# A change to a kernel

A Trainium2 kernel in Tile for eight cores. Each change is traced through the code before it is run; then its result is given, and at the end why.

## The inputs

From the reference program:

~~~python
kernel_name = 'mk_decoder_postln_d1_seqx_r4_ad560f'
~~~

The reference program's inputs, by name, type and shape, before any split over the cores:

~~~text
x: bfloat16 [8, 256, 512]
fside_S2_0: bfloat16 [256]
ctx_2048: bfloat16 [8, 256, 512]
L0_attn_w_qkv: bfloat16 [1536, 512]
L0_attn_w_proj: bfloat16 [512, 512]
L0_xattn_k: bfloat16 [32, 512]
L0_ffn_gate: bfloat16 [8, 512]
L0_ffn_expert_bias: bfloat16 [8]
L0_ffn_w1: bfloat16 [8, 256, 512]
L0_ffn_w2: bfloat16 [8, 512, 256]
L0_ffn_w3: bfloat16 [8, 256, 512]
L0_ffn_shared_w1: bfloat16 [256, 512]
L0_ffn_shared_w2: bfloat16 [512, 256]
L0_ffn_shared_w3: bfloat16 [256, 512]
~~~

## The kernel

This version passes the check below.

~~~python
import numpy as np
import ml_dtypes
import concourse.bass as bass
import concourse.tile as tile
from concourse import mybir
from concourse.replica_groups import get_cc_xor_peer_info
F32 = mybir.dt.float32
BF = mybir.dt.bfloat16
F16 = mybir.dt.float16
I16 = mybir.dt.int16
ALU = mybir.AluOpType
ACTF = mybir.ActivationFunctionType
AX = mybir.AxisListType
ALL8 = ("core_a", "core_b", "hbm")
SCALE = 32 ** (-0.5)
NEG = -9e15
def input_shard_spec():
    return {
        "x": (ALL8, None, None),
        "ctx_2048": (ALL8, None, None),
        "L0_attn_w_qkv": (("core_a", "core_b"), "hbm"),
        "L0_attn_w_proj": (("core_a", "core_b"), "hbm"),
        "L0_ffn_w1": (ALL8, None, None),
        "L0_ffn_w2": (ALL8, None, None),
        "L0_ffn_w3": (ALL8, None, None),
        "L0_ffn_shared_w1": (ALL8, None),
        "L0_ffn_shared_w2": (ALL8, None),
        "L0_ffn_shared_w3": (ALL8, None),
    }
def _consts():
    p = np.arange(128)
    ident = np.eye(128, dtype=np.float32)
    tri = np.where(p[None, :] > p[:, None], NEG, 0.0)
    triT = np.where(p[:, None] > p[None, :], NEG, 0.0)
    bd = (p[:, None] // 8 == p[None, :] // 8).astype(np.float32)
    return np.concatenate([ident, tri, triT, bd], 1).astype(ml_dtypes.bfloat16)
def bc(ap, axis, n):
    ap = ap.unsqueeze(axis)
    sh = list(ap.shape)
    sh[axis] = n
    return ap.to_broadcast(sh)
def flip(ap):
    a = [list(d) for d in ap.ap]
    st, n = a[-1]
    a[-1] = [-st, n]
    return bass.AP(tensor=ap.tensor, offset=ap.offset + st * (n - 1), ap=a)
def kernel(tc, ins, outs):
    nc = tc.nc
    V, S, T, G, SY = nc.vector, nc.scalar, nc.tensor, nc.gpsimd, nc.sync
    out = outs[0]
    RG = [list(range(8))]
    def mm(o, l, r, start=True, stop=True, **kw):
        return T.matmul(o, l, r, start=start, stop=stop, **kw)
    cdram = nc.inline_tensor(_consts(), name="cst")
    kpad = nc.dram_tensor("kpad", [32, 640], BF)
    with (
        tc.sbuf_pool(name="cp", bufs=1) as cp,
        tc.sbuf_pool(name="wk", bufs=2) as wk,
        tc.psum_pool(name="ps", bufs=2) as ps,
    ):
        body = tc.block(name="body", schedule_with_timeline_sim=True)
        body.__enter__()
        def pst(shape, dt, tag, bufs):
            return ps.tile(shape, dt, name=tag, tag=tag, bufs=bufs)
        def tp(shape, dt):
            return pst(shape, dt, "tp", 2)[:]
        def bank(shape, g):
            return pst(shape, F32, f"mm{g}", 2)
        def acc(shape):
            return pst(shape, F32, "acc", 2)
        x_sb = cp.tile([128, 2, 512], BF, name="x_sb")
        c_sb = cp.tile([128, 2, 512], BF, name="c_sb")
        cst = cp.tile([128, 512], BF, name="cst")
        xsrc = ins["x"][0].rearrange("(t p) f -> p t f", p=128)
        wn = cp.tile([128, 4, 256], BF, name="wn")
        S.dma_start(out=wn[:, 0:3, :], in_=ins["L0_attn_w_qkv"][:, :].rearrange("(b p) c -> p b c", p=128))
        SY.dma_start(out=cst[:, 0:128], in_=cdram[:, 0:128])
        SY.dma_start(out=wn[:, 3, :], in_=ins["L0_attn_w_proj"][:, :])
        SY.dma_start(out=x_sb[:], in_=xsrc)
        SY.dma_start(out=cst[:, 128:512], in_=cdram[:, 128:512])
        ident = cst[:, 0:128]
        m_rm = cst[:, 128:256]
        m_tm = cst[:, 256:384]
        bdm = cst[:, 384:512]
        sx0 = wk.tile([128, 1024], BF, name="sx0", tag="r1", bufs=2)
        sx1 = wk.tile([128, 1024], BF, name="sx1", tag="y", bufs=2)
        kz = sx0[0:32, 0:640]
        def w2k(shape, dt, name):
            return cp.tile(shape, dt, name=name, tag="w2k", bufs=4)
        w1n = w2k([128, 2, 512], BF, "w1n")
        w3n = w2k([128, 2, 512], BF, "w3n")
        w2n = w2k([128, 4, 256], BF, "w2n")
        s1n = sx1[0:32, 0:512]
        s3n = sx1[0:32, 512:1024]
        s2n = sx0[0:64, 640:896]
        g_n = wk.tile([8, 512], BF, name="g_n", bufs=1)
        ebb = cp.tile([128, 8], BF, name="ebb")
        fsb = cp.tile([128, 2], BF, name="fsb")
        SY.dma_start(out=w1n[:], in_=ins["L0_ffn_w1"][0].rearrange("(b p) c -> p b c", p=128))
        SY.dma_start(out=kz[:, 128:640], in_=ins["L0_xattn_k"][:, :])
        def load_w32(after):
            for w in (w3n, w2n):
                G.tensor_copy(w[0:1, 0, 0:1], after)
            SY.dma_start(out=w3n[:], in_=ins["L0_ffn_w3"][0].rearrange("(b p) c -> p b c", p=128))
            SY.dma_start(out=w2n[:], in_=ins["L0_ffn_w2"][0].rearrange("(b p) c -> p b c", p=128))
        def load_rest():
            for w in (c_sb[:, 0, :], s1n, s3n, s2n, g_n[:], ebb[:], fsb[:]):
                S.copy(w[0:1, 0:1], ew[0][0:1, 0, 0:1])
            SY.dma_start(out=s1n, in_=ins["L0_ffn_shared_w1"][:, :])
            SY.dma_start(out=s3n, in_=ins["L0_ffn_shared_w3"][:, :])
            SY.dma_start(out=s2n, in_=ins["L0_ffn_shared_w2"][:, :])
            SY.dma_start(out=c_sb[:], in_=ins["ctx_2048"][0].rearrange("(t p) f -> p t f", p=128))
            SY.dma_start(out=g_n[:], in_=ins["L0_ffn_gate"][:, :])
            SY.dma_start(out=ebb[:], in_=ins["L0_ffn_expert_bias"].rearrange("(o e) -> o e", o=1).to_broadcast([128, 8]))
            with nc.allow_non_contiguous_dma(reason="tiny"):
                SY.dma_start(out=fsb[:], in_=ins["fside_S2_0"].rearrange("(t p) -> p t", p=128))
        strip = cp.tile([128, 32, 512], BF, name="strip")
        def pad_k(after):
            S.activation(kz[:, 0:128], after[0:32], ACTF.Copy, scale=0.0)
            SY.dma_start(out=kpad[:, :], in_=kz)
        def load_strips():
            for j in range(4):
                src = bass.AP(tensor=kpad, offset=1 + j * 8 * 640, ap=[[1, 128], [640, 8], [1, 512]])
                SY.dma_start(out=strip[:, j * 8:(j + 1) * 8, :], in_=src)
        ones = cp.tile([128, 128], BF, name="ones")
        G.memset(ones[:], 1.0)
        id16 = cp.tile([128, 128], F16, name="id16")
        G.tensor_copy(id16[:], ident)
        mhalf = cp.tile([128, 1], F32, name="mhalf")
        G.memset(mhalf[:], -0.5)
        nmTs = []
        for i in range(3):
            n_ = cp.tile([128, 128], BF, name=f"nmT{i}")
            G.memset(n_[:], 0.0)
            nmTs.append(n_)
        Vt = cp.tile([128, 2, 16, 33], F16, name="Vt")
        G.memset(Vt[:, :, :, 32:33], 1.0)
        def act_max(*jobs):
            for x in jobs:
                am = wk.tile([128, 1], F32, name="am")
                V.tensor_reduce(am[:], x[0], axis=AX.X, op=ALU.max, apply_absolute_value=True)
                x.append(am)
        def act_scale(*jobs):
            for x in jobs:
                rs = wk.tile([128, 1], F32, name="rs")
                V.tensor_scalar(rs[:], x[2][:], 1e-5, 1.0 / 127.0, op0=ALU.max, op1=ALU.mult)
                x.append(rs)
            for x in jobs:
                inv = wk.tile([128, 1], F32, name="inv")
                V.reciprocal(inv[:], x[3][:])
                x.append(inv)
        def act_round(*jobs):
            for x in jobs:
                qi = wk.tile([128, 512], I16, name="qi")
                V.tensor_scalar(qi[:], x[0], x[4][:], 127.0, op0=ALU.mult, op1=ALU.min)
                V.tensor_scalar(x[1], qi[:], -128.0, x[3][:], op0=ALU.max, op1=ALU.mult)
        def act_quant(src, dst):
            x = [src, dst]
            act_max(x)
            act_scale(x)
            act_round(x)
        def transpose4(src_of, dst, dt, idt, eng):
            pt = tp([128, 4, 128], dt)
            for k in range(4):
                T.transpose(pt[:, k, :], src_of(k), idt)
            if eng is S:
                S.copy(dst, pt)
            else:
                eng.tensor_copy(dst, pt)
        xqT = cp.tile([128, 4, 256], F16, name="xqT", tag="xT")
        xqs = [wk.tile([128, 512], F16, name="xq") for _ in range(2)]
        xps = {}
        def x_trans(t):
            xps[t] = tp([128, 4, 128], F16)
            for k in range(4):
                T.transpose(xps[t][:, k, :], xqs[t][:, k * 128:(k + 1) * 128], id16[:])
        def x_evac(t, eng):
            eng.tensor_copy(xqT[:, :, t * 128:(t + 1) * 128], xps[t])
        swm = cp.tile([128, 2], F32, name="swm")
        sws = cp.tile([128, 2], F32, name="sws")
        tot = cp.tile([128, 2], F32, name="tot")
        asum = cp.tile([128, 3], F32, name="asum")
        asums = cp.tile([128, 8, 3], F32, name="asums")
        ez = cp.tile([128, 4096], BF, name="ez", tag="z")
        aj = ez[:, 0:512].rearrange("p (a f) -> p a f", a=2)
        ones32 = cp.tile([128, 128], F32, name="ones32")
        G.memset(ones32[:], 1.0)
        wm = ez[:, 512:1280].rearrange("p (k f) -> p k f", k=2)
        wmp = ez[:, 1280:1536].rearrange("p (k f) -> p k f", k=2)
        wis = [ez[:, 1536 + i * 384:1920 + i * 384].bitcast(I16) for i in range(3)]
        ew = [cp.tile([128, 8, 384], BF, name="ewA", tag="A8", bufs=2), cp.tile([128, 8, 384], BF, name="ewB", tag="bigB")]
        ewP = cp.tile([128, 8, 256], BF, name="ewP")
        def exchange(*jobs):
            with tc.collective(replica_groups=RG, shared_outs=[d for d, _ in jobs], sems=len(jobs)) as cc:
                incs = [cc.remote_dma_broadcast_einops(d, s_, remote_sem=sem, repeat="R p f -> S p R f") for (d, s_), sem in zip(jobs, cc.sems)]
                for (d, _), sem, inc in zip(jobs, cc.sems, incs):
                    cc.wait_inc(sem, inc, acquire=[d])
        mine_t = cp.tile([128, 4096], BF, name="mine", tag="A8", bufs=2)
        mine = mine_t[:, 0:3456]
        def expert_d():
            for hb in range(2):
                dst = mine[:, 2048 + hb * 512:2048 + (hb + 1) * 512].rearrange("p (k c) -> p k c", k=4)
                transpose4(lambda k: w2n[:, k, hb * 128:(hb + 1) * 128], dst, BF, ident, S)
        def expert_up(wsrc, wi_, hbs=(0, 1)):
            dst = mine[:, wi_ * 1024:(wi_ + 1) * 1024].rearrange("p (k h) -> p k h", k=4)
            for hb in hbs:
                transpose4(lambda k: wsrc[:, hb, k * 128:(k + 1) * 128], dst[:, :, hb * 128:(hb + 1) * 128], BF, ident, S)
        early = tc.manual_schedule(engines={mybir.EngineType.PE, mybir.EngineType.DVE, mybir.EngineType.Activation})
        early.__enter__()
        V.tensor_reduce(asum[:, 0:1], wn[:, 0:2, :], axis=AX.XY, op=ALU.add, apply_absolute_value=True)
        S.activation(aj[:, 0, :], wn[:, 2, :], ACTF.Abs, accum_out=asum[:, 1:2])
        S.activation(aj[:, 1, :], wn[:, 3, :], ACTF.Abs, accum_out=asum[:, 2:3])
        exchange((asums[:], asum[:]))
        load_w32(asum[0:1, 2:3])
        wt = pst([128, 2, 4, 128], BF, "acc", 2)
        for kk in range(2):
            for b in range(4):
                T.transpose(wt[:, kk, b, :], wn[:, b, kk * 128:(kk + 1) * 128], ident)
        axs = [[x_sb[:, t, :], xqs[t][:]] for t in range(2)]
        act_max(*axs)
        wb = bank([128, 512], 1)
        def warm(n):
            for _ in range(n):
                mm(wb[:], ident, x_sb[:, 0, :])
        warm(2)
        pts = acc([128, 8, 3])
        mm(pts[:], ones32[:], asums[:])
        def w_scale(g, src):
            V.tensor_reduce(tot[:, g:g + 1], src, axis=AX.XY, op=ALU.add)
            V.tensor_scalar(swm[:, g:g + 1], tot[:, g:g + 1], 1.0 / ((1536 if g == 0 else 512) * 512), 1e-5, op0=ALU.mult, op1=ALU.max)
            V.reciprocal(sws[:, g:g + 1], swm[:, g:g + 1])
        def quant_1(dst, src, wi, si, eng):
            if eng is S:
                S.activation(wi, src, ACTF.Copy, scale=sws[:, si:si + 1])
            else:
                V.tensor_scalar(wi, src, sws[:, si:si + 1], 1.0, op0=ALU.mult, op1=ALU.min)
        def quant_2(dst, src, wi):
            V.tensor_scalar(dst, wi, -1.0, 1.0, op0=ALU.max, op1=ALU.min)
        act_scale(*axs)
        def wj(kk):
            return wm[:, kk, :], wt[:, kk, 0:3, :].rearrange("p b f -> p (b f)"), wis[kk]
        expert_up(w1n, 0, (0,))
        warm(2)
        w_scale(0, pts[:, :, 0:2])
        quant_1(*wj(0), 0, V)
        quant_1(*wj(1), 0, S)
        expert_up(w1n, 0, (1,))
        quant_2(*wj(0))
        quant_2(*wj(1))
        act_round(axs[0])
        expert_up(w3n, 1, (0,))
        warm(2)
        x_trans(0)
        act_round(axs[1])
        x_evac(0, V)
        x_trans(1)
        x_evac(1, V)
        expert_up(w3n, 1, (1,))
        wjp = (wmp, wt[:, :, 3, :], wis[2][:, 0:256].rearrange("p (k f) -> p k f", k=2))
        w_scale(1, pts[:, :, 2:3])
        quant_1(*wjp, 1, S)
        quant_2(*wjp)
        exchange((ew[0][:], wm[:, 0, :]), (ew[1][:], wm[:, 1, :]), (ewP[:], ez[:, 1280:1536]))
        pad_k(ew[0][:, 0, 0:128])
        load_rest()
        load_strips()
        bigA = cp.tile([128, 4096], F16, name="bigA", tag="bigA")
        qkT = bigA[:, 0:2048].rearrange("p (b n) -> p b n", b=8)
        PT0 = bigA[:, 2048:4096].rearrange("p (r a n) -> p r a n", r=4, a=1)
        PTs = [PT0, None]
        pqs = {}
        for kk in range(2):
            for n, pr in enumerate((0, 2, 1, 3)):
                if kk == 0:
                    pqs[pr] = bank([128, 2, 256], n % 2)
                for b2 in range(2):
                    o = pr * 2 + b2
                    for hb in range(2):
                        mm(pqs[pr][:, b2, :], ew[kk][:, o // 3 * 2 + hb, o % 3 * 128:o % 3 * 128 + 128], xqT[:, hb * 2 + kk, :],
                           start=(kk == 0 and b2 == 0 and hb == 0), stop=(kk == 1 and hb == 1), skip_group_check=True)
                if kk == 1:
                    if n % 2:
                        V.tensor_scalar(qkT[:, pr * 2:pr * 2 + 2, :], pqs[pr][:], swm[:, 0:1], None, op0=ALU.mult)
                    else:
                        S.activation(qkT[:, pr * 2:pr * 2 + 2, :], pqs[pr][:], ACTF.Copy, scale=swm[:, 0:1])
        def v_proj(t):
            if True:
                pv = acc([128, 512])
                for k in range(4):
                    kk, hb = k // 2, k % 2
                    l = xqT[:, hb * 2 + kk, t * 128:(t + 1) * 128]
                    mm(pv[:, 0:128], l, ew[kk][:, 4 + hb, 256:384], start=(k == 0), stop=(k == 3), skip_group_check=True)
                    mm(pv[:, 128:512], l, ew[kk][:, 6 + hb, :], start=False, stop=(k == 3), skip_group_check=True)
                S.activation(Vt[:, t, :, 0:32], pv[:].rearrange("p (h d) -> p h d", h=16), ACTF.Copy, scale=swm[:, 0:1])
        v_proj(0)
        expert_d()
        v_proj(1)
        early.__exit__(None, None, None)
        def expert_down():
            pt = tp([128, 384], BF)
            for k in range(4):
                T.transpose(pt[:, k * 32:(k + 1) * 32], s1n[:, k * 128:(k + 1) * 128], ident[0:32, 0:32])
                T.transpose(pt[:, 128 + k * 32:128 + (k + 1) * 32], s3n[:, k * 128:(k + 1) * 128], ident[0:32, 0:32])
            for hb in range(2):
                T.transpose(pt[:, 256 + hb * 64:256 + (hb + 1) * 64], s2n[:, hb * 128:(hb + 1) * 128], ident[0:64, 0:64])
            S.copy(mine[:, 3072:3456], pt)
        every = cp.tile([128, 8, 3456], BF, name="every")
        def all_gather_weights():
            with tc.collective(replica_groups=RG, shared_outs=[every[:]], sems=1) as cc:
                (recv,) = cc.sems
                inc = cc.remote_dma_broadcast_einops(every[:], mine, remote_sem=recv, repeat="R p f -> S p R f")
                cc.wait_inc(recv, inc, acquire=[every[:]])
        gT = cp.tile([128, 4, 8], BF, name="gT")
        def gate_trans():
            pt = tp([128, 4, 8], BF)
            for k in range(4):
                T.transpose(pt[:, k, :], g_n[:, k * 128:(k + 1) * 128], ident[0:8, 0:8])
            S.copy(gT[:], pt)
        cT = cp.tile([128, 2, 4, 128], BF, name="cT")
        c2x = cp.tile([128, 2, 64, 8, 8], BF, name="c2x")
        BD = cp.tile([128, 2, 128], F16, name="BD")
        fs32 = cp.tile([128, 2], F32, name="fs32")
        def ctx_prep(t):
            transpose4(lambda k: c_sb[:, t, k * 128:(k + 1) * 128], cT[:, t, :, :], BF, ident, S)
            cTf = wk.tile([128, 4, 128], BF, name="cTf", bufs=1)
            cfl = wk.tile([128, 512], BF, name="cfl", tag="pxc", bufs=1)
            G.tensor_copy(flip(cfl[:]), c_sb[:, t, :])
            transpose4(lambda k: cfl[:, (3 - k) * 128:(4 - k) * 128], cTf[:], BF, ident, S)
            for m in range(4):
                G.tensor_copy(c2x[:, t, m * 16:(m + 1) * 16].rearrange("p a j i -> p (a j) i"), bc(cTf[:, m, :], 2, 8))
        def layernorm(y, h_out, f_out):
            st = wk.tile([128, 6], F32, name="st")
            V.bn_stats(st[:], y)
            mv = wk.tile([128, 2], F32, name="mv")
            V.bn_aggr(mv[:], st[:])
            ve = wk.tile([128, 1], F32, name="ve")
            V.tensor_scalar(ve[:], mv[:, 1:2], 1e-5, None, op0=ALU.add)
            rstd = wk.tile([128, 1], F32, name="rstd")
            G.tensor_tensor(rstd[:], ve[:], mhalf[:], op=ALU.pow)
            V.tensor_scalar(h_out, y, mv[:, 0:1], rstd[:], op0=ALU.subtract, op1=ALU.mult)
            if f_out is not None:
                nb = wk.tile([128, 1], F32, name="nb")
                V.scalar_tensor_tensor(nb[:], mv[:, 0:1], -1.0, rstd[:], op0=ALU.mult, op1=ALU.mult)
                S.activation(f_out, y, ACTF.Identity, scale=rstd[:], bias=nb[:])
        x1 = cp.tile([128, 2, 512], F32, name="x1")
        x1h = cp.tile([128, 2, 512], F16, name="x1h")
        nms, red = {}, {}
        def wave(kind, shape):
            return pst(shape, F32, kind, 2)
        def scores(t, half, kinds=("mm0", "mm0", "mm1", "mm1")):
            mt = t + 1
            nb = 4 // mt
            nm = wk.tile([128, 4 * nb], BF, name=f"nm{t}")
            nms[t, half] = nm
            srs = [wave(kinds[r], [128, nb, mt, 128]) for r in range(4)]
            for r2 in (0, 2):
                for r in (r2, r2 + 1):
                    mm(srs[r][:, :, t, :], ident, bc(m_rm, 1, nb), start=True, stop=False, skip_group_check=True)
                for bi in range(nb):
                    b = half * nb + bi
                    for mb in range(mt):
                        for r in (r2, r2 + 1):
                            mm(srs[r][:, bi, mb, :],
                           qkT[32 * r:32 * r + 32, b, t * 128:(t + 1) * 128],
                           qkT[32 * r:32 * r + 32, 4 + b, mb * 128:(mb + 1) * 128],
                           start=False, stop=True, skip_group_check=True)
            red[t, half] = srs
        def score_max(t, half):
            nb = 4 // (t + 1)
            nm, srs = nms[t, half], red[t, half]
            for r in range(4):
                V.tensor_reduce(nm[:].rearrange("p (b r) -> p r b", r=4)[:, r, :], srs[r][:].rearrange("p b a m -> p b (a m)"), axis=AX.X, op=ALU.max, negate=True)
        def maxT(t, half):
            nb = 4 // (t + 1)
            pn = tp([4 * nb, 128], BF)
            T.transpose(pn, nms[t, half][:], ident)
            nt = nmTs[0] if t == 0 else nmTs[1 + half]
            (S.copy if t == 0 else V.tensor_copy)(nt[0:4 * nb, :], pn)
        def expo(t, half, kinds=("mm0", "mm0", "mm1", "mm1")):
            mt = t + 1
            nb = 4 // mt
            nt = nmTs[0] if t == 0 else nmTs[1 + half]
            srs = [wave(kinds[r], [128, nb, mt, 128]) for r in range(4)]
            for r2 in (0, 2):
                for r in (r2, r2 + 1):
                    mm(srs[r][:, :, t, :], ident, bc(m_tm, 1, nb), start=True, stop=False, skip_group_check=True)
                    for bi in range(nb):
                        hl = 4 * bi + r
                        mm(srs[r][:, bi], ident[:, hl:hl + 1].to_broadcast([128, 128]), bc(nt[:], 1, mt), start=False, stop=False, skip_group_check=True)
                for bi in range(nb):
                    b = half * nb + bi
                    for mb in range(mt):
                        for r in (r2, r2 + 1):
                            mm(srs[r][:, bi, mb, :],
                           qkT[32 * r:32 * r + 32, 4 + b, mb * 128:(mb + 1) * 128],
                           qkT[32 * r:32 * r + 32, b, t * 128:(t + 1) * 128],
                           start=False, stop=True, skip_group_check=True)
            for r in range(4):
                S.activation(PTs[t][:, r, half, :], srs[r][:].rearrange("p b a m -> p (b a m)"), ACTF.Exp, scale=SCALE)
        def pv_half(t, hh, att):
            mt = t + 1
            po = pst([128, 8, 33], F32, "tp" if t == 0 else "acc", 2)
            for hl in range(8):
                h = hh * 8 + hl
                b, r = h // 4, h % 4
                for mb in range(mt):
                    if t == 0:
                        l = PTs[0][:, r, 0, b * 128:(b + 1) * 128]
                    else:
                        o = ((b % 2) * 2 + mb) * 128
                        l = PTs[1][:, r, b // 2, o:o + 128]
                    mm(po[:, hl, :], l, Vt[:, mb, h, :], start=(mb == 0), stop=(mb == mt - 1))
            ri = wk.tile([128, 8], F32, name="ri")
            V.reciprocal(ri[:], po[:, :, 32])
            V.tensor_tensor(att[:, hh * 8:(hh + 1) * 8, :], po[:, :, 0:32], bc(ri[:], 2, 32), op=ALU.mult)
        def attn_out(t, att):
            oq = wk.tile([128, 512], F16, name="xq")
            act_quant(att[:].rearrange("p h d -> p (h d)"), oq[:])
            oqT = wk.tile([128, 4, 128], F16, name="oqT", bufs=1)
            transpose4(lambda k: oq[:, k * 128:(k + 1) * 128], oqT[:], F16, id16[:], V)
            pp = acc([128, 512])
            for k in range(4):
                mm(pp[:], oqT[:, k, :], ewP[:].rearrange("p (g h) f -> p h g f", h=2)[:, k // 2, :, k % 2 * 128:k % 2 * 128 + 128], start=(k == 0), stop=(k == 3))
            y = wk.tile([128, 512], F32, name="y", tag="y", bufs=2)
            V.scalar_tensor_tensor(y[:], pp[:], swm[:, 1:2], x_sb[:, t, :], op0=ALU.mult, op1=ALU.add)
            layernorm(y[:], flip(x1h[:, t, :]), x1[:, t, :])
        def new_att():
            return wk.tile([128, 16, 32], F32, name="att", bufs=1)
        shw = []
        def gather_shared():
            for w in range(2):
                sw_ = w2k([128, 4, 256], BF, f"shw{w}")
                G.tensor_copy(sw_[:].rearrange("p k (r c) -> p k r c", r=8),
                              every[:, :, 3072 + w * 128:3200 + w * 128].rearrange("p r (k c) -> p k r c", k=4))
                shw.append(sw_)
        vTs = {}
        r1s = {}
        def xpre(t):
            vT = wk.tile([128, 4, 128], F16, name="vT")
            vTs[t] = vT
            transpose4(lambda k: x1h[:, t, (3 - k) * 128:(4 - k) * 128], vT[:], F16, id16[:], S)
        def skip_diag():
            G.tensor_copy(fs32[:], fsb[:])
            for t in range(2):
                S.activation(BD[:, t, :], bdm, ACTF.Copy, scale=fs32[:, t:t + 1])
        def skip(t):
            pxc = wk.tile([128, 512], F16, name="pxc", tag="pxc", bufs=1)
            G.tensor_tensor(pxc[:], x1[:, t, :], c_sb[:, t, :], op=ALU.mult)
            psk = tp([128, 512], F32)
            mm(psk, BD[:, t, :], pxc[:])
            r1 = wk.tile([128, 512], F32, name="r1", tag="r1", bufs=2)
            r1s[t] = r1
            V.tensor_tensor(r1[:], psk, c_sb[:, t, :], op=ALU.mult)
            G.tensor_tensor(r1[:], r1[:], x1[:, t, :], op=ALU.add)
        kvs, zs = {}, {}
        def xattn(t, q):
            vT = vTs[t]
            if q == 0:
                kvs[t] = cp.tile([128, 2, 4, 8, 8, 8], F16, name="kv", tag="A8", bufs=2)
                zs[t] = cp.tile([128, 4, 16, 64], F16, name="z", tag="z", bufs=1)
            kv, z = kvs[t], zs[t]
            for mb in range(4):
                V.tensor_tensor(
                    kv[:, q, mb],
                    bc(vT[:, mb, q * 64:(q + 1) * 64].rearrange("p (h i) -> p h i", i=8), 2, 8),
                    c2x[:, t, mb * 16 + q * 8:mb * 16 + q * 8 + 8], op=ALU.mult)
            ysb = cp.tile([128, 4, 8, 64], F16, name="ysb", tag="B4", bufs=2)
            for g in range(4):
                Y = bank([128, 2, 4, 64], 0)
                for hh in range(2):
                    hl = g * 2 + hh
                    for d in range(4):
                        mm(Y[:, hh, d:4, :], strip[:, t * 16 + q * 8 + hl, 128 * d:128 * (d + 1)],
                           kv[:, q, 0:4 - d, hl].rearrange("p m j i -> p m (j i)"), start=(d == 0), stop=(d == 3), skip_group_check=True)
                S.copy(ysb[:, :, g * 2:g * 2 + 2, :].rearrange("p l h c -> p h l c"), Y[:])
            for lb in range(4):
                V.tensor_tensor(
                    z[:, lb, q * 8:(q + 1) * 8].rearrange("p h (j i) -> p h j i", i=8),
                    ysb[:, lb].rearrange("p h (j i) -> p h j i", i=8),
                    bc(cT_x(t, lb, q), 2, 8), op=ALU.mult)
        def xout(t):
            z = zs[t]
            xo = acc([128, 512])
            for lb in range(4):
                zz = z[:, lb].rearrange("p h (j i) -> p (h j) i", i=8)
                for i in range(8):
                    mm(xo[:, lb * 128:(lb + 1) * 128], zz[:, :, i], id16[:], start=(i == 0), stop=(i == 7))
            y = wk.tile([128, 512], F32, name="y", tag="y", bufs=2)
            V.tensor_tensor(y[:], xo[:], r1s[t][:], op=ALU.add)
            layernorm(y[:], x1h[:, t, :], None)
        def cT_x(t, lb, q):
            return cT[:, t, lb, q * 64:(q + 1) * 64].rearrange("p (h i) -> p h i", i=8)
        x2T = cp.tile([128, 4, 256], F16, name="x2T", tag="xT")
        ring = {}
        def gate(t):
            transpose4(lambda k: x1h[:, t, k * 128:(k + 1) * 128], x2T[:, :, t * 128:(t + 1) * 128], F16, id16[:], S)
            sbc = w2k([128, 8, 128], F16, f"sbc{t}")
            pg = bank([128, 8], 1)
            for k in range(4):
                mm(pg[:], x2T[:, k, t * 128:(t + 1) * 128], gT[:, k, :], start=(k == 0), stop=(k == 3))
            th = wk.tile([128, 8], F32, name="th")
            S.activation(th[:], pg[:], ACTF.Tanh, scale=0.5)
            sc = wk.tile([128, 8], F32, name="sc")
            V.tensor_scalar(sc[:], th[:], 0.5, 0.5, op0=ALU.mult, op1=ALU.add)
            sb = wk.tile([128, 8], F32, name="sb")
            V.tensor_tensor(sb[:], sc[:], ebb[:], op=ALU.add)
            m8 = wk.tile([128, 8], F32, name="m8")
            V.max(m8[:], sb[:])
            sg = wk.tile([128, 8], F16, name="sg")
            V.scalar_tensor_tensor(sg[:], sb[:], m8[:, 1:2], sc[:], op0=ALU.is_ge, op1=ALU.mult)
            for q in range(2):
                pb = bank([128, 4, 128], 1)
                for e4 in range(4):
                    e = q * 4 + e4
                    mm(pb[:, e4, :], sg[:, e:e + 1].to_broadcast([128, 128]), id16[:])
                S.copy(sbc[:, q * 4:q * 4 + 4, :], pb[:])
            return sbc
        def moe(t, sbc, mid=None):
            om = acc([128, 512])
            mm(om[:], id16[:], x1h[:, t, :], start=True, stop=False)
            steps = [8] + list(range(8))
            hs = {}
            def slot(m, name, base, size, cnt):
                i = ring.get(name, 0)
                ring[name] = i + 1
                return m[:, base + (i % cnt) * size:base + (i % cnt + 1) * size]
            def up(e):
                xt = x2T[:, :, t * 128:(t + 1) * 128]
                if e == 8:
                    rhs = xt
                    l1 = lambda k, hb: shw[0][:, k, hb * 128:hb * 128 + 128]
                    l3 = lambda k, hb: shw[1][:, k, hb * 128:hb * 128 + 128]
                else:
                    rhs = slot(mA, "xs", 0, 512, 5).rearrange("p (k n) -> p k n", k=4)
                    V.tensor_tensor(rhs, xt, bc(sbc[:, e, :], 1, 4), op=ALU.mult)
                    l1 = lambda k, hb: every[:, e, k * 256 + hb * 128:k * 256 + hb * 128 + 128]
                    l3 = lambda k, hb: every[:, e, 1024 + k * 256 + hb * 128:1024 + k * 256 + hb * 128 + 128]
                hp = bank([128, 4, 128], 1)
                for n, l in ((0, l1), (2, l3)):
                    for hb in range(2):
                        for k in range(4):
                            mm(hp[:, n + hb, :], l(k, hb), rhs[:, k, :], start=(k == 0), stop=(k == 3))
                sil = slot(mA, "sil", 2560, 512, 3).bitcast(F32).rearrange("p (a n) -> p a n", a=2)
                S.activation(sil, hp[:, 0:2, :], ACTF.Silu)
                h = slot(mB, "h", 0, 256, 6).bitcast(BF).rearrange("p (a n) -> p a n", a=2)
                V.tensor_tensor(h, hp[:, 2:4, :], sil, op=ALU.mult)
                hs[e] = h
            def down(e, first, last):
                for hb in range(2):
                    if e == 8:
                        r = every[:, :, 3328 + hb * 64:3328 + (hb + 1) * 64]
                    else:
                        r = every[:, e, 2048 + hb * 512:2048 + (hb + 1) * 512]
                    mm(om[:], hs[e][:, hb, :], r, start=(first and hb == 0), stop=(last and hb == 1))
            D = 2
            for n, e in enumerate(steps):
                if n == 6 and mid is not None:
                    mid()
                up(e)
                if n >= D:
                    down(steps[n - D], False, False)
            for n in range(D):
                down(steps[9 - D + n], False, n == D - 1)
            layernorm(om[:], yo[:, t, :], None)
        def gather(t):
            res = cp.tile([128, 8, 512], BF, name="res", tag="A8", bufs=2)
            with tc.collective(replica_groups=RG, shared_outs=[res[:]], sems=1) as cc:
                (recv,) = cc.sems
                inc = cc.remote_dma_broadcast_einops(res[:], yo[:, t, :], remote_sem=recv, repeat="R p f -> S p R f")
                cc.wait_inc(recv, inc, acquire=[res[:]])
            SY.dma_start(out=out[:, t * 128:(t + 1) * 128, :].rearrange("b p f -> p b f"), in_=res[:])
        yo = cp.tile([128, 2, 512], BF, name="yo")
        def last_res():
            res = cp.tile([128, 8, 512], BF, name="res", tag="A8", bufs=2)
            G.memset(res[:], 0.0)
            return res
        def gather_last(t, res):
            with tc.collective(replica_groups=RG, shared_outs=[res[:]], sems=1) as cc:
                (recv,) = cc.sems
                for arm in tc.SwitchCoreId([mybir.EngineType.Pool], n=512):
                    rank = arm.logical % 8
                    peer = get_cc_xor_peer_info(arm.logical, rank, node_id_4=arm.node_id_4)
                    cc.remote_dma(res[:, rank, :], yo[:, t, :], remote_sem=recv, pid=peer.peer_pid,
                                  routing_id=peer.peer_routing_id, dma_engine_mask=peer.peer_dma_mask)
                    if rank == 0:
                        inc = sum(bin(get_cc_xor_peer_info(arm.logical + r, r, node_id_4=arm.node_id_4).peer_dma_mask).count("1") for r in range(8))
                        cc.wait_inc(recv, inc, acquire=[res[:]])
            SY.dma_start(out=out[:, t * 128:(t + 1) * 128, :].rearrange("b p f -> p b f"), in_=res[:])
        yo = cp.tile([128, 2, 512], BF, name="yo")
        scores(0, 0)
        score_max(0, 0)
        maxT(0, 0)
        scores(1, 0)
        score_max(1, 0)
        expo(0, 0, ("acc", "acc", "mm0", "mm0"))
        maxT(1, 0)
        scores(1, 1, ("mm1", "mm1", "acc", "acc"))
        score_max(1, 1)
        att = new_att()
        pv_half(0, 0, att)
        pv_half(0, 1, att)
        bigB = cp.tile([128, 4096], F16, name="bigB", tag="bigB")
        PTs[1] = bigB[:].rearrange("p (r a n) -> p r a n", r=4, a=2)
        expo(1, 0)
        maxT(1, 1)
        attn_out(0, att)
        ctx_prep(0)
        expo(1, 1)
        expert_down()
        gate_trans()
        ctx_prep(1)
        skip_diag()
        all_gather_weights()
        xpre(0)
        att = new_att()
        pv_half(1, 0, att)
        pv_half(1, 1, att)
        attn_out(1, att)
        xattn(0, 0)
        skip(0)
        xpre(1)
        xattn(0, 1)
        xout(0)
        gather_shared()
        sb0 = gate(0)
        xattn(1, 0)
        skip(1)
        xattn(1, 1)
        xout(1)
        mA = cp.tile([128, 4096], F16, name="moeA", tag="bigA")
        mB = cp.tile([128, 4096], F16, name="moeB", tag="bigB")
        sbs = {}
        def gate1():
            sbs[1] = gate(1)
        moe(0, sb0, gate1)
        gather(0)
        res1 = last_res()
        moe(1, sbs[1])
        body.__exit__(None, None, None)
        gather_last(1, res1)
~~~

## The check

Each version is built for the chip and then run in the instruction-level simulator with its race detector on. The run must end, and the outputs must be finite and agree with the reference within bounds. A version can fail by a data race, a semaphore race, a deadlock, NaN or inf, wrong values, a read of memory that it has not written, or a refusal by the build. The simulator fills memory that was never written with NaN and refuses most reads of bytes that still belong to an earlier tile. Tile gives a tile its slot at its first write; tiles of one tag take their slots in the order in which the code first writes them, while other ready work may be reordered; a deadlock over slots is found when the kernel is built. The race detector takes semaphore waits and drains, with what follows from them, as order. Queue order serves between TensorE's matmuls and transposes, except in the row-tile case below; on another engine it does not order a compute instruction's write after an earlier compute instruction's read, whatever the distance. It also counts as data races, when nothing orders them, two engines on one PSUM bank and 32-partition quadrant, reads included; two matmuls from different row tiles of one tiling mode into one bank and quadrant; and two Pool instructions in which different Q7 cores both read or both write the same 16 partitions, the cores being counted from each operand's start partition. A wait on an engine's compute instruction covers its earlier compute instructions. Most reads of SBUF or PSUM bytes last written under another tensor's name are refused, padding included.

## Change 1, to the kernel above

~~~diff
--- before.py
+++ after.py
@@ -293,8 +293,6 @@
                     mm(pv[:, 128:512], l, ew[kk][:, 6 + hb, :], start=False, stop=(k == 3), skip_group_check=True)
                 S.activation(Vt[:, t, :, 0:32], pv[:].rearrange("p (h d) -> p h d", h=16), ACTF.Copy, scale=swm[:, 0:1])
         v_proj(0)
-        expert_d()
-        v_proj(1)
         early.__exit__(None, None, None)
         def expert_down():
             pt = tp([128, 384], BF)
@@ -333,9 +331,9 @@
             V.bn_stats(st[:], y)
             mv = wk.tile([128, 2], F32, name="mv")
             V.bn_aggr(mv[:], st[:])
+            rstd = wk.tile([128, 1], F32, name="rstd")
             ve = wk.tile([128, 1], F32, name="ve")
             V.tensor_scalar(ve[:], mv[:, 1:2], 1e-5, None, op0=ALU.add)
-            rstd = wk.tile([128, 1], F32, name="rstd")
             G.tensor_tensor(rstd[:], ve[:], mhalf[:], op=ALU.pow)
             V.tensor_scalar(h_out, y, mv[:, 0:1], rstd[:], op0=ALU.subtract, op1=ALU.mult)
             if f_out is not None:
@@ -438,7 +436,7 @@
         def xpre(t):
             vT = wk.tile([128, 4, 128], F16, name="vT")
             vTs[t] = vT
-            transpose4(lambda k: x1h[:, t, (3 - k) * 128:(4 - k) * 128], vT[:], F16, id16[:], S)
+            transpose4(lambda k: x1h[:, t, (3 - k) * 128:(4 - k) * 128], vT[:], F16, id16[:], V)
         def skip_diag():
             G.tensor_copy(fs32[:], fsb[:])
             for t in range(2):
@@ -473,11 +471,11 @@
                         mm(Y[:, hh, d:4, :], strip[:, t * 16 + q * 8 + hl, 128 * d:128 * (d + 1)],
                            kv[:, q, 0:4 - d, hl].rearrange("p m j i -> p m (j i)"), start=(d == 0), stop=(d == 3), skip_group_check=True)
                 S.copy(ysb[:, :, g * 2:g * 2 + 2, :].rearrange("p l h c -> p h l c"), Y[:])
-            for lb in range(4):
+                hs_ = slice(g * 2, g * 2 + 2)
                 V.tensor_tensor(
-                    z[:, lb, q * 8:(q + 1) * 8].rearrange("p h (j i) -> p h j i", i=8),
-                    ysb[:, lb].rearrange("p h (j i) -> p h j i", i=8),
-                    bc(cT_x(t, lb, q), 2, 8), op=ALU.mult)
+                    z[:, :, q * 8 + g * 2:q * 8 + g * 2 + 2].rearrange("p l h (j i) -> p l h j i", i=8),
+                    ysb[:, :, hs_].rearrange("p l h (j i) -> p l h j i", i=8),
+                    bc(cT[:, t, :, q * 64 + g * 16:q * 64 + g * 16 + 16].rearrange("p l (h i) -> p l h i", i=8), 3, 8), op=ALU.mult)
         def xout(t):
             z = zs[t]
             xo = acc([128, 512])
@@ -554,7 +552,7 @@
                     mm(om[:], hs[e][:, hb, :], r, start=(first and hb == 0), stop=(last and hb == 1))
             D = 2
             for n, e in enumerate(steps):
-                if n == 6 and mid is not None:
+                if n == 4 and mid is not None:
                     mid()
                 up(e)
                 if n >= D:
@@ -589,13 +587,16 @@
         yo = cp.tile([128, 2, 512], BF, name="yo")
         scores(0, 0)
         score_max(0, 0)
+        scores(1, 0)
         maxT(0, 0)
-        scores(1, 0)
         score_max(1, 0)
+        v_proj(1)
+        ctx_prep(0)
         expo(0, 0, ("acc", "acc", "mm0", "mm0"))
         maxT(1, 0)
         scores(1, 1, ("mm1", "mm1", "acc", "acc"))
         score_max(1, 1)
+        ctx_prep(1)
         att = new_att()
         pv_half(0, 0, att)
         pv_half(0, 1, att)
@@ -604,17 +605,16 @@
         expo(1, 0)
         maxT(1, 1)
         attn_out(0, att)
-        ctx_prep(0)
         expo(1, 1)
-        expert_down()
-        gate_trans()
-        ctx_prep(1)
-        skip_diag()
-        all_gather_weights()
         xpre(0)
         att = new_att()
         pv_half(1, 0, att)
         pv_half(1, 1, att)
+        expert_d()
+        expert_down()
+        gate_trans()
+        skip_diag()
+        all_gather_weights()
         attn_out(1, att)
         xattn(0, 0)
         skip(0)
~~~

### Trace

1. The diff, hunk by hunk.
 - `expert_d()` and `v_proj(1)` leave the manual schedule: `mine`, `w2n`, tags tp and acc, `Vt`, `ew`.
 - `rstd` is created before `ve`: two small wk tags.
 - `xpre` evacuates with V rather than S: tp PSUM into `vT`.
 - The final multiply of `xattn` moves into the `g` loop: `z`, `ysb`, `cT`, with new five-dimensional views.
 - `mid()` runs at n == 4 rather than 6: tag mm1, `sbc1`.
 - `scores(1, 0)` moves ahead of `maxT(0, 0)`; `v_proj(1)` moves down to after `score_max(1, 0)` and both `ctx_prep` calls move up; the expert, gate and gather block moves to after `pv_half(1, 1)`.

2. `v_proj(1)`: does anything overwrite its inputs first? It reads `xqT` (tag xT), `ew[0]` (A8) and `ew[1]` (bigB). The next tile of tag bigB is first written in `expo(1, 0)`, the next xT in `gate(0)`, and the A8 sequence is mine, ewA, kv. All later users come after the call in code order, and the slot releases include its reads. Its output `Vt[:, 1]` is first needed by `pv_half(1, 0)`, still later. In acc, the order is pv(0), pv(1), then two from `expo(0, 0)`: unchanged.

3. Outside the manual schedule, could `pv[:, 128:512]` with `start=False` run ahead of the k == 0 `start=True` into `pv[:, 0:128]`? Both need the same `xqT` slice and `ew[0]` and write one bank of the one tile `pv`, where Tile gives two TensorE instructions queue order, so the start comes first.

4. `expert_d()`: does `mine` get complete before it is sent? Columns 0:2048 are written in the manual part, 2048:3072 by `expert_d`, 3072:3456 by `expert_down`; `all_gather_weights()` follows both. In w2k, `w2n` now lives longer. The sequence is w1n, w3n, w2n, shw0, then shw1, sbc0, sbc1 on reused slots. `w2n` ends before `gather_shared`, so no circle forms. For tag y, sx1 is last read by `expert_down`, which precedes the y of `attn_out(1)`.

5. `ctx_prep` early: `c_sb` is loaded by `load_rest()`, earlier in the code. Tag pxc goes cfl0, cfl1, pxc0, pxc1 in both versions. `cTf` has one buffer, so the second call waits for Pool's four `c2x` copies, which depend on nothing later. Tag tp alternates two banks, each emptied by a copy before the next use.

6. `scores(1, 0)` before `maxT(0, 0)`: its four banks need only the reductions of `score_max(0, 0)`, issued just before. `maxT` reads `nms[0, 0]` in SBUF, under its own tag nm0. That holds. The `rstd` creation order changes no first write, since `ve` is still written first.

7. `xpre` on V: a copy with one PSUM F16 input to SBUF F16, legal as in `attn_out`. `mid()` at n == 4: steps 8, 0, 1, 2 are done, `gate(1)` takes mm1 banks after the hp evacuations and w2k after `w2n`. `x1h[:, 1]` is written by `xout(1)` earlier.

8. The new multiply. For q=0, g=0, is each operand written? `ysb[:, :, 0:2]` is written by the `S.copy` directly above; g=1 takes heads 2:4, g=3 heads 6:8. `z` takes q*8+g*2: 0, 2, up to 14 for q=1, g=3. `cT` takes columns q*64+g*16, ending at 128. The values match the old ones: column lb*128 + q*64 + h*8 + i, repeated over j.

9. Are the shapes legal? All are [128, 4, 2, 8, 8].
 - `z`: steps l 1024, h 64, j 8, i 1; h, j, i fold to 128 contiguous, leaving two free dims.
 - `ysb`: l 512, then 128 contiguous, two free dims.
 - `cT` with `bc(..., 3, 8)`: [128,4], [8,2], [0,8], [1,8]. Folding l with h would need l step 16, but it is 128; the zero step stops h–j and j–i folding. Four free dims remain.

10. The Trainium skill's page "DVE: scalar operands, raw-bit mode, write accounting and state across instructions" names the tensor_tensor layout `s3s3d3_tt` as three 3-D patterns. The SBUF page says partitions travel separately as a channel count, so those three are free dims. The old `cT` operand used exactly three: [8,8], [0,8], [1,8]. The `kv` product likewise loops over mb with three. The new operand has one pair too many, and every call of `xattn` issues it.

11. Weighing: the moves trace clean, so the earliest and schedule-independent fault is the four-free-dim `cT` operand of a VectorE tensor_tensor, met when the instruction is built or encoded. The remaining doubt is whether the builder splits or otherwise encodes such an operand, which no printed line shows. The forecast is a build refusal.

Verdict before the run: the build refuses it (chance of passing: 27 in 100).

### Result

The version passed the check.

## Why change 1 passed

A near version was refused by the build:

~~~text
AssertionError: tensor_scalar on nc.gpsimd: op0=add and op1=pow must each be one of bypass, add, subtract, mult, max, min, is_equal, is_gt, is_ge, is_le, is_lt, the Pool engine's TENSOR_SCALAR op set (neuron-cc: NCC_IXCG966 "Instruction engine check failed (Pool)"; a bit-vector op pair is a Vector-engine-only form there, NCC_IBIR766). not_equal and the bit-vector ops run on nc.vector.tensor_scalar; divide, pow, mod and abs_max on neither engine's tensor_scalar
~~~

From that version to this one:

~~~diff
--- before.py
+++ after.py
@@ -333,5 +333,7 @@
             V.bn_aggr(mv[:], st[:])
             rstd = wk.tile([128, 1], F32, name="rstd")
-            G.tensor_scalar(rstd[:], mv[:, 1:2], 1e-5, -0.5, op0=ALU.add, op1=ALU.pow)
+            ve = wk.tile([128, 1], F32, name="ve")
+            V.tensor_scalar(ve[:], mv[:, 1:2], 1e-5, None, op0=ALU.add)
+            G.tensor_tensor(rstd[:], ve[:], mhalf[:], op=ALU.pow)
             V.tensor_scalar(h_out, y, mv[:, 0:1], rstd[:], op0=ALU.subtract, op1=ALU.mult)
             if f_out is not None:
~~~

The change reorders the tile calls for `rstd` and `ve` but keeps the computation. `V.tensor_scalar(ve[:], mv[:, 1:2], 1e-5, None, op0=ALU.add)` adds epsilon on VectorE, and `G.tensor_tensor(rstd[:], ve[:], mhalf[:], op=ALU.pow)` takes the power on Pool, with `mhalf` set by `G.memset(mhalf[:], -0.5)`.

The near version fused both into `G.tensor_scalar(..., op0=ALU.add, op1=ALU.pow)`. The message states the rule: on Pool each op of a tensor_scalar must belong to a listed set. `add` is in it, `pow` is not, and `pow` is allowed on neither engine's tensor_scalar. The two-line form avoids the instruction, and the passing build accepted `pow` in a Pool tensor_tensor.

The moved calls keep their slots safe. `v_proj(1)` still precedes `expo(1, 0)`, the next writer of tag bigB. `expert_down()` still reads `s1n` and `s3n` before `attn_out(1)` first writes its y, of the same tag as `sx1`. `expert_d()` and `expert_down()` still precede `all_gather_weights()`.

The new `cT` operand with four free dims was accepted by the build and gave right values in the simulator. No chip was run.

The trace in hindsight. Step 10 went wrong: "The new operand has one pair too many". Its numbers in step 9 are right (l 128, h 8, j 0, i 1), but the page names `s3s3d3_tt` only as a layout of three 3-D patterns without immediates. It neither ties that layout to tensor_tensor nor says that it is the only form a tensor_tensor can take. Step 11 builds its forecast on this error. The SBUF page speaks of a 4-D tensor layout with the partition count apart, which fits four free dims. That page was used for the partition count and its 4-D layout was passed over.

Step 6 was right about the `rstd` hunk: only the tile calls move, and `op=ALU.pow` on `G.tensor_tensor` is an unchanged line of the version that had already passed.

Step 5 is loose: `pv_half(0, ...)` also uses tag tp, emptied by a reciprocal and a multiply, not a copy. Slots in step 4 recount correctly.

To carry over. When a change touches a normalisation written for Pool, check each op against the instruction form that carries it: here `pow` is refused in tensor_scalar and accepted in tensor_tensor. Do not infer an operand's dimension limit from the name of one instruction layout.
